# A change to a kernel

A Trainium2 kernel in raw Bass. Each change is traced through the code before it is run; then its result is given, and at the end why.

## The inputs

From the reference program:

~~~python
kernel_name = 'mk_hybrid_d1_jaxref_r8_3cb341'
~~~

The reference program's inputs, by name, type and shape:

~~~text
L0_attn_a_x: float32 [2, 1024, 128]
L0_attn_a_W_q: float32 [1024, 128]
L0_attn_a_W_k: float32 [1024, 128]
L0_attn_a_W_v: float32 [1024, 128]
L0_attn_a_W_o: float32 [128, 1024]
L0_attn_b_W_Iq: float32 [128, 128]
L0_attn_b_W_Ik: float32 [128, 128]
L0_attn_b_W_Iw: float32 [4, 128]
L0_attn_b_gate_bias: float32 [4]
L0_attn_b_head_importance_bias: float32 [16]
L0_attn_b_W_q: float32 [128, 128]
L0_attn_b_W_k: float32 [128, 128]
L0_attn_b_W_v: float32 [128, 128]
L0_attn_b_W_gv: float32 [128, 128]
L0_attn_b_W_go: float32 [128, 128]
L0_attn_b_W_o: float32 [128, 128]
L0_ffn_router_w: float32 [8, 128]
L0_ffn_W1: float32 [8, 128, 512]
L0_ffn_b1: float32 [8, 512]
L0_ffn_W2: float32 [8, 512, 128]
L0_ffn_b2: float32 [8, 128]
~~~

## The kernel

This version passes the check below. Parts that the changes do not touch are left out, as marked.

~~~python
from contextlib import ExitStack
import concourse.bass as bass
import numpy as np
from concourse import mybir
F32 = mybir.dt.float32
BF16 = mybir.dt.bfloat16
I32 = mybir.dt.int32
ALU = mybir.AluOpType
ACT = mybir.ActivationFunctionType
AX_X = mybir.AxisListType.X
P = 128
BATCH, SEQ, D = 2, 1024, 128
TOKENS = BATCH * SEQ
TILES = TOKENS // P
QT = SEQ // P
GROUPS = TILES // 4
# ... lines 17 to 19 left out
HEADS, HD = 16, 8
IDX_HEADS, D_IDX = 4, 32
HPI = HEADS // IDX_HEADS
TOP_ROUNDS = 32 // 8
SINK = 4
ROPE_BASE = 1250
PAIRS = BATCH * IDX_HEADS
SPLITS = 6
Q_PART = [0, 1, 2, 0, 1, 0]
K_PART = [0, 0, 0, 1, 1, 2]
M_ROWS = 2
STACK = M_ROWS + SPLITS * HD
VW = HD + 1
MASKED = -1.0e30
TAKEN = -3.0e38
FUTURE = -2.0e38
FLOOR = -1.0e38
SINK_KEY = 3.0e38
EXPERTS, FF = 8, 512
FC = FF // P
CAP = 320
SLOTS = TOKENS + (EXPERTS - 1) * CAP
# ... lines 42 to 48 stand in the diff
    if w <= 256:
        n = 512 // w
        n = min(n, HPI)
        return [(h, n, 0, w) for h in range(0, HPI, n)]
    return [(h, 1, c, min(512, w - c)) for h in range(HPI) for c in range(0, w, 512)]
MX_BASE = [0]
KB_BASE = [0]
# ... lines 56 to 61 stand in the diff
ETILE = []
_n = 0
for _g in EGROUPS:
    ETILE.append(_n)
    _n += len(_g[2])
GTILES = _n
class Banks:
    def __init__(self, ready, freed):
        self.ready, self.freed = ready, freed
        self.index, self.engine, self.nth, self.count = {}, [], [], {"act": 0, "dve": 0}
    def add(self, key, engine):
        self.index[key] = len(self.engine)
# ... lines 74 to 85 left out
def hybrid_block(nc, x, Wq_a, Wk_a, Wv_a, Wo_a, W_Iq, W_Ik, gate_bias, W_q, W_k, W_v, W_gv, W_go, W_o,
                 router_w, W1, b1, W2, b2, rope_cos, rope_sin, out):
    with ExitStack() as ctx:
        def sb(name, shape, dt=F32):
            return ctx.enter_context(nc.sbuf_tensor(name, shape, dt))
        def sem(name):
            return ctx.enter_context(nc.semaphore(name))
        def dram(name, shape, dt=F32):
            return nc.dram_tensor(name, shape, dt, kind="Internal").ap()
        PS = ctx.enter_context(nc.psum_tensor("PS", [P, 8, 512], F32))
        ident = sb("ident", [P, P])
        ident_b = sb("ident_b", [P, P], BF16)
        ident4_b = sb("ident4_b", [P, HPI, P], BF16)
# ... lines 99 to 103 left out
        X = sb("X", [P, TILES, D])
        XN = sb("XN", [P, TILES, D])
        XNT = sb("XNT", [P, TOKENS])
# ... lines 107 to 117 left out
        b1T = sb("b1T", [P, EXPERTS * FC])
        b2r = sb("b2r", [1, EXPERTS * D])
        gbr = sb("gbr", [1, PAIRS])
        neg_gb = sb("neg_gb", [P, PAIRS])
        W1s = sb("W1s", [P, EXPERTS, FF])
# ... lines 123 to 129 stand in the diff
        XG = arena[:, 0:GTILES * D].rearrange("p (j d) -> p j d", d=D)
        XGT = [arena[:, 4736 + 512 * i:4736 + 512 * (i + 1)] for i in range(2)]
        H = [arena[:, 5760 + 2048 * i:5760 + 2048 * (i + 1)].rearrange("p (f n) -> p f n", f=FC) for i in range(2)]
# ... lines 133 to 150 stand in the diff
        SG = [sb(f"SG{i}", [P, D]) for i in range(2)]
        rcos = arena[:, 0:1024]
        rsin = arena[:, 1024:2048]
# ... lines 154 to 160 stand in the diff
        rden = sb("rden", [P, HPI])
        lg = sb("lg", [P, TILES, EXPERTS])
        r8a = sb("r8a", [P, TILES, EXPERTS])
        r8b = sb("r8b", [P, TILES, EXPERTS])
        ex = sb("ex", [P, TILES, EXPERTS])
# ... lines 166 to 177 left out
        x_loaded = sem("x_loaded")
        wa_loaded = [sem(f"wa_loaded{i}") for i in range(4)]
        small_loaded = sem("small_loaded")
        experts_loaded = sem("experts_loaded")
        consts_set = sem("consts_set")
        pool_step = sem("pool_step")
        arena_zeroed = sem("arena_zeroed")
        slots_zeroed = sem("slots_zeroed")
        ps_ready = sem("ps_ready")
        act_freed, dve_freed = sem("act_freed"), sem("dve_freed")
        var_ready, std_ready, xn_ready, xnT_ready = sem("var_ready"), sem("std_ready"), sem("xn_ready"), sem("xnT_ready")
        dve_step = sem("dve_step")
        prepared = sem("prepared")
        g_ready, u_ready, m_ready = sem("g_ready"), sem("u_ready"), sem("m_ready")
        logit_ready, exp_ready, onehot_ready, skey_ready, kr_ready, pos_ready = (
            sem("logit_ready"), sem("exp_ready"), sem("onehot_ready"), sem("skey_ready"), sem("kr_ready"), sem("pos_ready"))
        scattered = sem("scattered")
        group_loaded = [sem(f"group_loaded{g}") for g in range(len(EGROUPS))]
        xgT_ready, h_ready, y_ready, y_stored, gathered = (
            sem("xgT_ready"), sem("h_ready"), sem("y_ready"), sem("y_stored"), sem("gathered"))
        idx_ready, idx_stored = sem("idx_ready"), sem("idx_stored")
        rope_loaded, parts_ready = sem("rope_loaded"), sem("parts_ready")
# ... lines 200 to 206 stand in the diff
            sem("mx_ready"), sem("mx_read"), sem("mh_ready"), sem("mt_ready"), sem("mrow_ready"))
# ... lines 208 to 217 stand in the diff
        for k in PREP:
            bk.add(k, "act")
        def plan_xt(k):
            for g in range(GROUPS):
                bk.add(("xT", k, g), "act")
        def plan_residual(k):
            for g in range(GROUPS):
                bk.add(("res", k, g), "dve")
        def plan_ffn(f):
            bk.add(("logits", f), "dve")
            bk.add(("counts", f), "dve")
            for g in range(GROUPS):
# ... lines 230 to 251 left out
        for o in range(2):
            for c in range(GROUPS):
# ... lines 254 to 260 left out
        plan_residual(1)
        plan_xt(4)
        plan_ffn(1)
        Y_STORES = 16 * sum(1 + (rows[-1] < P) for _, _, rows in EGROUPS)
        LN_AT = {0: 0, 1: 1, 2: 2, 4: 3}
# ... lines 266 to 283 stand in the diff
                n, o, part, par = k
                if isinstance(n, int):
                    return parts_by_pair[n, o, part, :, par].rearrange("a d t -> d a t")
                return parts_by_pair[bass.ds(n, 1), o, part, :, par].rearrange("n a d t -> d (n a) t")
        class Idx:
            def __getitem__(self, k):
# ... lines 290 to 292 left out
                return idx_by_pair[o, bass.ds(n, 1)].rearrange("n d t -> (n d) t")
        part_n, idx_n = Parts(), Idx()
        parts_by_pair = dram("parts_by_pair", [PAIRS, 2, 3, 2, 2, HD, SEQ], BF16)
        idx_by_pair = dram("idx_by_pair", [2, PAIRS, D_IDX, SEQ])
        @block.sync
        def _(sp):
# ... lines 299 to 316 left out
            sp.dma_start(XS[0:whole * P, :].rearrange("(p j) d -> p (j d)", p=P),
                         arena[:, 8192:8192 + whole * D]).then_inc(slots_zeroed, 16)
            sp.dma_start(XS[whole * P:SLOTS, :], arena[0:SLOTS - whole * P, 8192:8192 + D]).then_inc(slots_zeroed, 16)
# ... lines 320 to 340 left out
            for o in range(2):
                sp.wait_ge(idx_ready, GROUPS * (o + 1))
# ... lines 343 to 345 left out
            for o in range(2):
                for c in range(GROUPS):
                    i = GROUPS * o + c
                    b, t0 = c // 2, (c % 2) * 512
                    sp.wait_ge(parts_ready, i + 1)
                    for a in range(3):
                        for hi in range(IDX_HEADS):
                            sp.dma_start(parts_by_pair[b * IDX_HEADS + hi, o, a].rearrange("a b d t -> (a b d) t")
                                         [:, t0:t0 + 512], parts[i % 2][32 * hi:32 * hi + 32, a, :]
                                         ).then_inc(parts_stored[i % 2], 16)
            for i in range(2):
                sp.wait_ge(parts_stored[i], 16 * 12 * GROUPS)
            sp.wait_ge(idx_stored, 16 * 4)
            sp.wait_ge(v_ready, TILES)
# ... lines 360 to 385 stand in the diff
                sp.wait_ge(res_ready, g + 1)
                sp.dma_start(ot[:, 4 * g:4 * g + 4, :], X[:, 4 * g:4 * g + 4, :]).then_inc(out_stored, 16)
            sp.wait_ge(out_stored, 16 * GROUPS)
        @block.gpsimd
        def _(pool):
            steps = [0]
            def step(ins):
                steps[0] += 1
                ins.then_inc(pool_step, 1)
            def settle():
                pool.wait_ge(pool_step, steps[0])
            step(pool.memset(ones[:, :], 1.0))
# ... lines 398 to 414 left out
            pool.sem_inc(consts_set, 1)
            pool.memset(arena[:, 8192:8192 + SLOTS // P * D], 0.0).then_inc(arena_zeroed, 1)
# ... lines 417 to 420 left out
            pool.sem_inc(consts_set, 1)
            def move_tokens(f):
# ... lines 423 to 425 left out
                for t in range(TILES):
                    pool.indirect_dma_start(out=XS[:, :], out_offset=bass.IndirectOffsetOnAxis(ap=pos[:, t:t + 1], axis=0),
                                            in_=XN[:, t, :], in_offset=None).then_inc(scattered, 16)
                pool.wait_ge(y_stored, Y_STORES * (f + 1))
                pool.wait_ge(scattered, 16 * TILES * (f + 1))
                for t in range(TILES):
                    pool.indirect_dma_start(out=XN[:, t, :], out_offset=None, in_=YS[:, :],
# ... lines 433 to 442 stand in the diff
                step(pool.memset(KS[s][0:M_ROWS, :, :], 1.0))
# ... lines 444 to 457 stand in the diff
                    pool.affine_select(out=kv[:, w - P:w], in_=kv[:, w - P:w], pattern=[[-1, P]], compare_op=ALU.is_ge,
                                       fill=FUTURE, base=0, channel_multiplier=1).then_inc(key_step, 1)
                    pool.wait_ge(key_step, 3 * j + 2)
                    pool.memset(kv[:, 0:SINK], SINK_KEY).then_inc(key_step, 1)
# ... lines 462 to 484 stand in the diff
                pool.wait_ge(iter_go, it + 1)
                pool.sem_inc(iter_seen, 1)
            move_tokens(1)
        @block.scalar
        def _(act):
            def copy_out(key, dst, src, done, func=ACT.Copy, **kw):
                act.activation(dst, src, func, **kw).then_inc(done, 1)
            for i in range(2):
                k = bk.read(act, f"wbT{i}")
                src = PS[:, k, :].rearrange("p (a d) -> p a d", d=P)
                act.copy(wbT[:, 4 * i:4 * i + 4, :], src).then_inc(prepared, 1)
                if i == 0:
                    for o in range(2):
                        pr = src[:, 2 + o, :].rearrange("p (c r) -> p c r", r=2)
                        dw = wswT[:, o, :].rearrange("p (c r) -> p c r", r=2)
                        act.copy(dw[:, :, 0], pr[:, :, 1]).then_inc(prepared, 1)
                        act.copy(dw[:, :, 1], pr[:, :, 0]).then_inc(prepared, 1)
# ... lines 502 to 504 left out
                act.sem_inc(act_freed, 1)
            k = bk.read(act, "small")
            act.copy(rwT[:, :], PS[:, k, 0:EXPERTS]).then_inc(prepared, 1)
            act.copy(b1T[:, :], PS[:, k, 64:64 + EXPERTS * FC]).then_inc(prepared, 1)
            act.mul(neg_gb[:, :], PS[:, k, 128:128 + PAIRS], -1.0).then_inc(prepared, 1)
            act.wait_ge(prepared, 9)
            act.sem_inc(act_freed, 1)
            for i in range(2):
                k = bk.read(act, f"woT{i}")
                act.copy(wo_t[:, 4 * i:4 * i + 4, :], PS[:, k, :].rearrange("p (a d) -> p a d", d=P)).then_inc(act_freed, 1)
            for j, name in enumerate(("AT", "C")):
                for i in range(4):
                    k = bk.read(act, f"{name}{i}")
                    act.copy(big[:, j, 512 * i:512 * i + 512], PS[:, k, :]).then_inc(act_freed, 1)
            def transposed(k):
                if k in (0, 1, 2, 4):
# ... lines 521 to 523 left out
                    act.activation(std[:, :], meanvar[:, :, 1], ACT.Sqrt, bias=eps[:, 0:1]).then_inc(std_ready, 1)
                if k == 3:
                    act.wait_ge(xn_ready, TILES * (k + 1))
                for g in range(GROUPS):
                    b = bk.read(act, ("xT", k, g))
                    act.copy(XNT[:, 512 * g:512 * g + 512], PS[:, b, :]).then_inc(act_freed, 1)
            transposed(0)
            for b in range(BATCH):
                k = bk.read(act, ("G", b))
                act.copy(G[:, b, :], PS[:, k, 0:P]).then_inc(act_freed, 1)
                for i in range(4):
# ... lines 535 to 537 left out
                    act.copy(big[:, 2, 512 * i:512 * i + 512], PS[:, k, :]).then_inc(act_freed, 1)
                k = bk.read(act, ("M", b))
                act.mul(M[:, b, :], PS[:, k, 0:P], DK_A ** -0.5).then_inc(act_freed, 1)
            def ffn(f):
                act.wait_ge(logit_ready, f + 1)
                act.activation(ex[:, :, :], r8a[:, :, :], ACT.Exp).then_inc(exp_ready, 1)
                if f == 0:
                    act.wait_ge(slots_zeroed, 32)
                for g in range(GROUPS):
                    k = bk.read(act, ("keyrow", f, g))
                    act.copy(KR[:, 512 * g:512 * g + 512], PS[:, k, :]).then_inc(act_freed, 1)
                for g, (e, s0, rows) in enumerate(EGROUPS):
                    n = sum(rows)
                    for c in range(1, FC, 2):
# ... lines 552 to 554 left out
                        act.activation(H[g % 2][:, c, 0:n], PS[:, k, 0:n], ACT.Relu,
                                       bias=b1T[:, FC * e + c:FC * e + c + 1]).then_inc(act_freed, 1)
# ... lines 557 to 560 left out
                    act.copy(XG[:, j:j + full, :], y[:, 0:full, :]).then_inc(h_ready, 1)
                    if rows[-1] < P:
                        act.copy(XG[0:rows[-1], j + full, :], y[0:rows[-1], full, :]).then_inc(h_ready, 1)
                    h_count[0] += 1 + (rows[-1] < P)
                    act.wait_ge(h_ready, h_count[0])
                    act.sem_inc(act_freed, 1)
                    act.sem_inc(y_ready, 1)
# ... lines 568 to 571 left out
            for o in range(2):
                for c in range(GROUPS):
                    k = bk.read(act, ("idx", o, c))
                    act.copy(big[:, o, 512 * c:512 * c + 512], PS[:, k, :]).then_inc(idx_ready, 1)
                    act.wait_ge(idx_ready, GROUPS * o + c + 1)
                    act.sem_inc(act_freed, 1)
            act.wait_ge(idx_stored, 64)
            for t in range(TILES):
                k = bk.read(act, ("vg", t))
                act.activation(GO[:, t, :], PS[:, k, 256:384], ACT.Sigmoid).then_inc(sg_ready, 1)
                if t >= 2:
# ... lines 583 to 628 stand in the diff
                act.wait_ge(key_ready, NU)
                act.wait_ge(ft_ready, NU)
                act.sem_inc(iter_done, 1)
                act.wait_ge(iter_go, it + 1)
                act.sem_inc(iter_seen, 1)
# ... lines 634 to 637 left out
        def _(pe):
            def mm(out_, lhsT, rhs, start=True, stop=True):
                return pe.matmul(out_, lhsT, rhs, start=start, stop=stop, skip_group_check=True)
# ... lines 641 to 650 left out
            mm(PS[:, k, 128:128 + PAIRS], ones[0:1, :], gbr[:, :]).then_inc(ps_ready, 1)
# ... lines 652 to 659 left out
            for name in ("AT", "C"):
                if name == "C":
                    pe.wait_ge(act_freed, bk.nth[bk.index["woT1"]])
                for i in range(4):
                    par, c0 = i // 2, 4 * (i % 2)
# ... lines 665 to 677 left out
            def after_act(key):
                pe.wait_ge(act_freed, bk.nth[bk.index[key]])
# ... lines 680 to 705 left out
            def ffn(f, k_ln):
# ... lines 707 to 713 left out
                mm(PS[:, k, 0:2 * P], ones[:, :], og[:, :, :, :].rearrange("p a t e -> p (a t e)")).then_inc(ps_ready, 1)
# ... lines 715 to 731 left out
                for g, (e, s0, rows) in enumerate(EGROUPS):
                    n = sum(rows)
                    after_dve(("gx", f, g))
                    for c in range(FC):
                        k = bk.fill(pe, ("h", f, g, c))
                        mm(PS[:, k, 0:n], W1s[:, e, P * c:P * c + P], XGT[g % 2][:, 0:n]).then_inc(ps_ready, 1)
# ... lines 738 to 751 left out
            for o in range(2):
                for c in range(GROUPS):
                    after_act(("xT", 2, c))
                    k = bk.fill(pe, ("idx", o, c))
                    mm(PS[:, k, :], wbT[:, o, :], XNT[:, 512 * c:512 * c + 512]).then_inc(ps_ready, 1)
            for o in range(2):
                for c in range(GROUPS):
                    for name, w in (("rope", wbT[:, 2 + o, :]), ("ropesw", wswT[:, o, :])):
                        k = bk.fill(pe, (name, o, c))
                        mm(PS[:, k, :], w, XNT[:, 512 * c:512 * c + 512]).then_inc(ps_ready, 1)
            for t in range(TILES):
                k = bk.fill(pe, ("vg", t))
# ... lines 764 to 774 stand in the diff
                    for c in range(0, w, 512):
# ... lines 776 to 850 stand in the diff
                pe.wait_ge(o_ready, NU)
                pe.sem_inc(iter_done, 1)
                pe.wait_ge(iter_go, it + 1)
                pe.sem_inc(iter_seen, 1)
            transposes(3)
            for g in range(GROUPS):
                after_act(("xT", 3, g))
                k = bk.fill(pe, ("res", 1, g))
                for a in range(4):
                    t = 4 * g + a
                    ins = mm(PS[:, k, P * a:P * a + P], XNT[:, P * t:P * t + P], wbT[:, 7, :])
# ... lines 862 to 865 left out
        def _(dve):
            steps = [0]
            def step(ins):
                steps[0] += 1
                ins.then_inc(dve_step, 1)
# ... lines 871 to 875 left out
            def layer_norm(k):
# ... lines 877 to 887 left out
                for t in range(TILES):
                    dve.tensor_scalar(XN[:, t, :], X[:, t, :], meanvar[:, t, 0:1], rstd[:, t:t + 1],
                                      ALU.subtract, ALU.mult).then_inc(xn_ready, 1)
            def residual(k):
# ... lines 892 to 895 left out
                dve.wait_ge(dve_freed, bk.nth[bk.index[("res", k, GROUPS - 1)]])
# ... lines 897 to 903 left out
            def ffn(f):
# ... lines 905 to 907 left out
                best, e_m8, prob, pw, rin, dropped, base, over = (r1[:, i, :] for i in range(8))
# ... lines 909 to 972 left out
                for g in range(GROUPS):
                    xs = X[:, 4 * g:4 * g + 4, :]
                    ins = dve.tensor_tensor(xs, xs, XN[:, 4 * g:4 * g + 4, :], ALU.add)
# ... lines 976 to 988 left out
            for o in range(2):
                for c in range(GROUPS):
# ... lines 991 to 993 left out
                    dve.tensor_tensor(rt[0], PS[:, k, :], rcos[:, cols], ALU.mult).then_inc(dve_freed, 1)
                    k = bk.read(dve, ("ropesw", o, c))
                    dve.tensor_tensor(rt[1], PS[:, k, :], rsin[:, cols], ALU.mult).then_inc(dve_freed, 1)
                    dve.wait_ge(dve_freed, bk.nth[bk.index[("ropesw", o, c)]])
                    do(dve.tensor_tensor(rt[0], rt[0], rt[1], ALU.add))
                    if i >= 2:
                        dve.wait_ge(parts_stored[i % 2], 16 * 12 * (i // 2))
                    pt = parts[i % 2]
                    do(dve.tensor_copy(pt[:, 0, :], rt[0]))
                    do(dve.tensor_tensor(rt[0], rt[0], pt[:, 0, :], ALU.subtract))
                    do(dve.tensor_copy(pt[:, 1, :], rt[0]))
                    dve.tensor_tensor(pt[:, 2, :], rt[0], pt[:, 1, :], ALU.subtract).then_inc(parts_ready, 1)
                    dve.wait_ge(parts_ready, i + 1)
            dve.wait_ge(consts_set, 2)
            for t in range(TILES):
                k = bk.read(dve, ("vg", t))
                dve.wait_ge(sg_ready, 2 * t + 2)
                b, kb = t // QT, t % QT
                dve.tensor_tensor(VALL[:, b * IDX_HEADS:(b + 1) * IDX_HEADS, kb, :, 0:HD],
                                  PS[:, k, 0:P].rearrange("p (n h d) -> p n h d", n=IDX_HEADS, h=HPI),
                                  SG[t % 2][:, :].rearrange("p (n h d) -> p n h d", n=IDX_HEADS, h=HPI),
# ... lines 1015 to 1076 stand in the diff
                dve.sem_inc(iter_seen, 1)
            dve.wait_ge(sg_ready, 2 * TILES)
            for t in range(TILES):
                b, kb = t // QT, t % QT
                dve.tensor_tensor(XN[:, t, :].rearrange("p (n c) -> p n c", n=IDX_HEADS),
                                  OALL[:, b * IDX_HEADS:(b + 1) * IDX_HEADS, kb, :],
                                  GO[:, t, :].rearrange("p (n c) -> p n c", n=IDX_HEADS), ALU.mult).then_inc(xn_ready, 1)
# ... lines 1084 to 1113 left out
~~~

## The check

Each version is built for the chip and then run in the instruction-level simulator with its race detector on. The run must end, and the outputs must be finite and agree with the reference within bounds. A version can fail by a data race, a semaphore race, a deadlock, NaN or inf, wrong values, a read of memory that it has not written, or a refusal by the build. The simulator fills memory that was never written with NaN and refuses most reads of bytes that still belong to an earlier tile.

## Change 1, to the kernel above

~~~diff
--- before.py
+++ after.py
@@ -42,7 +42,7 @@
 EROWS = 2 * P
 EREST = CAP - EROWS
 ORDER = [0, 2, 4, 6, 7, 5, 3, 1]
-UNITS = [(s, qt) for s in range(2) for qt in ORDER]
+UNITS = [(hi, qt) for hi in range(IDX_HEADS) for qt in ORDER]
 NU = len(UNITS)
 def max_items(qt):
     w = P * (qt + 1)
@@ -56,6 +56,11 @@
 for _s, _qt in UNITS:
     MX_BASE.append(MX_BASE[-1] + len(max_items(_qt)))
     KB_BASE.append(KB_BASE[-1] + _qt + 1)
+AHEAD = 2
+LAG_BIAS, LAG_MAX, LAG_PV, LAG_OUT = 1, 2, 3, 4
+SLOTS8 = 2 * TOP_ROUNDS
+def share(items, slots, r):
+    return items[len(items) * r // slots:len(items) * (r + 1) // slots] if r < slots else []
 EGROUPS = [(0, 512 * g, [P] * 4) for g in range(4)] + [
     (e, TOKENS + (e - 1) * CAP, [P, P, EREST]) for e in range(1, EXPERTS)]
 EGROUPS = EGROUPS[4:] + EGROUPS[:4]
@@ -123,7 +128,7 @@
         W2s = sb("W2s", [P, EXPERTS, FC, D])
         G = sb("G", [P, BATCH, P])
         M = sb("M", [P, BATCH, P])
-        arena = sb("arena", [P, 13952])
+        arena = sb("arena", [P, 14848])
         wa = [arena[:, 1024 * i:1024 * (i + 1)].rearrange("p (c d) -> p c d", d=P) for i in range(4)]
         wb = arena[:, 4096:5120].rearrange("p (c d) -> p c d", d=P)
         wo_t = arena[:, 5120:6144].rearrange("p (c d) -> p c d", d=P)
@@ -133,18 +138,18 @@
         KR = arena[:, 9856:9856 + 2048]
         junk = arena[:, 11904:11904 + 2048]
         EXPK = [arena[:, 1024 * i:1024 * (i + 1)] for i in range(2)]
-        KEY = [arena[:, 2048 + 1024 * i:2048 + 1024 * (i + 1)] for i in range(2)]
-        PROB = [arena[:, 4096 + 512 * i:4096 + 512 * (i + 1)] for i in range(3)]
-        BIAS = [arena[:, 5632 + 512 * i:5632 + 512 * (i + 1)].bitcast(BF16) for i in range(4)]
-        KS = [arena[:, 7680 + 1024 * i:7680 + 1024 * (i + 1)].bitcast(BF16)
+        KEY = [arena[:, 2048 + 1024 * i:2048 + 1024 * (i + 1)] for i in range(3)]
+        PROB = [arena[:, 5120 + 512 * i:5120 + 512 * (i + 1)] for i in range(3)]
+        BIAS = [arena[:, 6656 + 512 * i:6656 + 512 * (i + 1)].bitcast(BF16) for i in range(4)]
+        KS = [arena[:, 8704 + 1024 * i:8704 + 1024 * (i + 1)].bitcast(BF16)
               .rearrange("p (a n) -> p a n", a=2) for i in range(2)]
-        QS = [arena[:, 9728 + 2048 * i:9728 + 2048 * (i + 1)].bitcast(BF16)
-              .rearrange("p (a b n) -> p a b n", a=2, b=2) for i in range(2)]
+        QSw = [arena[:, 10752 + 2048 * i:10752 + 2048 * (i + 1)] for i in range(2)]
+        QS = [v.bitcast(BF16).rearrange("p (a b n) -> p a b n", a=2, b=2) for v in QSw]
         IQ = [big[0:D_IDX, 1, 1024 * i:1024 * (i + 1)] for i in range(2)]
         IK = [big[0:D_IDX, 2, 1024 * i:1024 * (i + 1)] for i in range(2)]
-        OT = [sb(f"OT{i}", [HPI * VW, 512]) for i in range(2)]
+        OT = [sb(f"OT{i}", [P, P]) for i in range(2)]
         VA = [sb(f"VA{i}", [P, QT * HPI * VW]) for i in range(2)]
-        OST = [sb(f"OST{i}", [P, QT, HPI * HD]) for i in range(2)]
+        OST = [sb(f"OST{i}", [P, QT, HPI * HD]) for i in range(IDX_HEADS)]
         VALL = sb("VALL", [P, PAIRS, QT, HPI, VW])
         OALL = XNT[:, :].rearrange("p (n t c) -> p n t c", n=PAIRS, t=QT)
         GO = big[:, 0, :].rearrange("p (t d) -> p t d", d=D)
@@ -154,7 +159,7 @@
         rt = [arena[:, 2048 + 512 * i:2048 + 512 * (i + 1)] for i in range(4)]
         parts = [arena[:, 4096 + 768 * i:4096 + 768 * (i + 1)].bitcast(BF16)
                  .rearrange("p (a n) -> p a n", a=3) for i in range(2)]
-        top8 = [sb(f"top8_{i}", [P, 8]) for i in range(2)]
+        top8 = sb("top8", [P, 8])
         mx = sb("mx", [P, 2, HPI])
         negm = sb("negm", [P, HPI])
         mh = [sb(f"mh{i}", [P, 2, P], BF16) for i in range(2)]
@@ -200,7 +205,8 @@
         parts_stored = [sem(f"parts_stored{i}") for i in range(2)]
         sg_ready, v_ready = sem("sg_ready"), sem("v_ready")
         zero_rows_set, stack_ready = sem("zero_rows_set"), sem("stack_ready")
-        staged = [sem(f"staged{s}") for s in range(2)]
+        staged_idx = [sem(f"staged_idx{s}") for s in range(2)]
+        staged_qkv = [sem(f"staged_qkv{s}") for s in range(2)]
         ld_ready, expk_ready, nexp_ready, key_ready, top_step, bias_ready = (
             sem("ld_ready"), sem("expk_ready"), sem("nexp_ready"), sem("key_ready"), sem("top_step"), sem("bias_ready"))
         mx_ready, mx_read, mh_ready, mt_ready, mrow_ready = (
@@ -208,10 +214,11 @@
         key_step, bias_step, mx_step = sem("key_step"), sem("bias_step"), sem("mx_step")
         st_ready, prob_ready, pv_step, ot_ready, ft_ready, fin_step, o_ready = (
             sem("st_ready"), sem("prob_ready"), sem("pv_step"), sem("ot_ready"), sem("ft_ready"), sem("fin_step"), sem("o_ready"))
+        o_stored = sem("o_stored")
         LOOP_SEMS = [ld_ready, expk_ready, nexp_ready, key_ready, top_step, bias_ready, mx_ready, mx_read, mh_ready,
                      mt_ready, mrow_ready, key_step, bias_step, mx_step, st_ready, prob_ready, pv_step, ot_ready, ft_ready,
-                     fin_step, o_ready]
-        o_stored, iter_done, iter_seen, iter_go = sem("o_stored"), sem("iter_done"), sem("iter_seen"), sem("iter_go")
+                     fin_step, o_ready, o_stored]
+        iter_done, iter_seen, iter_go = sem("iter_done"), sem("iter_seen"), sem("iter_go")
         res_ready, out_stored = sem("res_ready"), sem("out_stored")
         bk = Banks(ps_ready, {"act": act_freed, "dve": dve_freed})
         PREP = ["wbT0", "wbT1", "small", "woT0", "woT1"] + [f"AT{i}" for i in range(4)] + [f"C{i}" for i in range(4)]
@@ -266,18 +273,18 @@
         block = ctx.enter_context(nc.Block())
         def stage_pair(sp, s, n):
             for o, dst in ((0, IQ[s]), (1, IK[s])):
-                sp.dma_start(dst, idx_n[o, n]).then_inc(staged[s], 16)
+                sp.dma_start(dst, idx_n[o, n]).then_inc(staged_idx[s], 16)
             for i in range(SPLITS):
                 for par in range(2):
                     r = 64 * par + M_ROWS + HD * i
-                    sp.dma_start(QS[s][r:r + HD, :, par, :], part_n[n, 0, Q_PART[i], par]).then_inc(staged[s], 16)
-                    sp.dma_start(KS[s][r:r + HD, :, :], part_n[n, 1, K_PART[i], par]).then_inc(staged[s], 16)
+                    sp.dma_start(QS[s][r:r + HD, :, par, :], part_n[n, 0, Q_PART[i], par]).then_inc(staged_qkv[s], 16)
+                    sp.dma_start(KS[s][r:r + HD, :, :], part_n[n, 1, K_PART[i], par]).then_inc(staged_qkv[s], 16)
             for par in range(2):
                 r = 64 * par
-                sp.dma_start(QS[s][r:r + M_ROWS, :, par, :], QS[s][r:r + M_ROWS, :, 1 - par, :]).then_inc(staged[s], 16)
+                sp.dma_start(QS[s][r:r + M_ROWS, :, par, :], QS[s][r:r + M_ROWS, :, 1 - par, :]).then_inc(staged_qkv[s], 16)
             nv = QT * HPI * VW
-            sp.dma_start(VA[s][:, :], VALLf[:, bass.ds(nv * n, nv)]).then_inc(staged[s], 16)
-        STAGE_DMAS = 2 + 4 * SPLITS + 2 + 1
+            sp.dma_start(VA[s][:, :], VALLf[:, bass.ds(nv * n, nv)]).then_inc(staged_qkv[s], 16)
+        IDX_DMAS, QKV_DMAS = 2, 4 * SPLITS + 2 + 1
         VALLf = VALL[:, :, :, :, :].rearrange("p n t h v -> p (n t h v)")
         class Parts:
             def __getitem__(self, k):
@@ -360,26 +367,25 @@
             sp.wait_ge(stack_ready, 1)
             stage_pair(sp, 0, 0)
             def iteration(it, last):
-                stage_pair(sp, 1, 2 * it + 1)
-                if not last:
-                    sp.wait_ge(pv_step, KB_BASE[NU // 2])
-                    sp.wait_ge(ft_ready, NU // 2)
-                    stage_pair(sp, 0, 2 * it + 2)
-                for s in range(2):
-                    sp.wait_ge(o_ready, NU // 2 * (s + 1))
-                    n = 2 * it + s
-                    sp.dma_start(XNT[:, bass.ds(256 * n, 256)],
-                             OST[s][:, :, :].rearrange("p t c -> p (t c)")).then_inc(o_stored, 16)
+                n0 = IDX_HEADS * it
+                stage_pair(sp, 1, n0 + 1)
+                for hi in range(IDX_HEADS):
+                    if hi < 2 or (hi == 2 and not last):
+                        sp.wait_ge(pv_step, KB_BASE[QT * (hi + 1)] * HPI)
+                        stage_pair(sp, hi % 2, n0 + hi + 2)
+                for hi in range(IDX_HEADS):
+                    sp.wait_ge(o_ready, QT * (hi + 1))
+                    sp.dma_start(XNT[:, bass.ds(256 * (n0 + hi), 256)], OST[hi][:, :, :].rearrange("p t c -> p (t c)")
+                                 ).then_inc(o_stored, 16)
+                sp.wait_ge(o_stored, 16 * IDX_HEADS)
                 sp.wait_ge(iter_done, 4 * it + 4)
-                sp.sem_inc(iter_seen, 1)
-                sp.wait_ge(o_stored, 32 * it + 32)
                 sp.sem_inc(iter_seen, 1)
                 for s_ in LOOP_SEMS:
                     sp.sem_clear(s_)
                 sp.sem_inc(iter_go, 1)
-            with sp.Fori(0, PAIRS // 2 - 1) as it:
+            with sp.Fori(0, BATCH - 1) as it:
                 iteration(it, False)
-            iteration(PAIRS // 2 - 1, True)
+            iteration(BATCH - 1, True)
             ffn_io(1)
             ot = out.rearrange("b (t p) d -> p (b t) d", p=P)
             for g in range(GROUPS):
@@ -433,10 +439,8 @@
                                             in_offset=bass.IndirectOffsetOnAxis(ap=pos[:, t:t + 1], axis=0)
                                             ).then_inc(gathered, 16)
             move_tokens(0)
-            for i in range(2):
-                pool.wait_ge(parts_stored[i], 16 * 12 * GROUPS)
             for s in range(2):
-                step(pool.memset(arena[:, 9728 + 2048 * s:9728 + 2048 * (s + 1)], 0.0))
+                step(pool.memset(QSw[s], 0.0))
                 step(pool.memset(KS[s][:, :, :], 0.0))
             settle()
             for s in range(2):
@@ -444,14 +448,14 @@
                 step(pool.memset(KS[s][64:64 + M_ROWS, :, :], 1.0))
             settle()
             pool.sem_inc(stack_ready, 1)
-            with pool.Fori(0, PAIRS // 2) as it:
+            with pool.Fori(0, BATCH) as it:
                 def key(j):
-                    s, qt = UNITS[j]
+                    hi, qt = UNITS[j]
                     w = P * (qt + 1)
-                    kv = KEY[j % 2]
+                    kv = KEY[j % 3]
                     pool.wait_ge(nexp_ready, j + 1)
-                    if j >= 2:
-                        pool.wait_ge(bias_ready, j - 1)
+                    if j >= 3:
+                        pool.wait_ge(bias_ready, j - 2)
                     pool.tensor_scalar(kv[:, 0:w], EXPK[j % 2][:, 0:w], FLOOR, 1.0, ALU.max, ALU.subtract
                                        ).then_inc(key_step, 1)
                     pool.wait_ge(key_step, 3 * j + 1)
@@ -462,23 +466,23 @@
                     pool.wait_ge(key_step, 3 * j + 3)
                     pool.sem_inc(key_ready, 1)
                 def bias(j):
-                    s, qt = UNITS[j]
+                    hi, qt = UNITS[j]
                     w = P * (qt + 1)
                     pool.wait_ge(top_step, 2 * TOP_ROUNDS * (j + 1))
                     if j >= 4:
                         pool.wait_ge(st_ready, KB_BASE[j - 3])
-                    ins = pool.tensor_scalar(BIAS[j % 4][:, 0:w], KEY[j % 2][:, 0:w], TAKEN, MASKED, ALU.is_gt, ALU.mult)
+                    ins = pool.tensor_scalar(BIAS[j % 4][:, 0:w], KEY[j % 3][:, 0:w], TAKEN, MASKED, ALU.is_gt, ALU.mult)
                     if qt == 0:
                         ins.then_inc(bias_step, 1)
-                        pool.wait_ge(bias_step, 1 + s)
+                        pool.wait_ge(bias_step, 1 + hi)
                         ins = pool.affine_select(out=BIAS[j % 4][:, 0:P], in_=BIAS[j % 4][:, 0:P], pattern=[[-1, P]],
                                                  compare_op=ALU.is_ge, fill=MASKED, base=0, channel_multiplier=1)
                     ins.then_inc(bias_ready, 1)
-                key(0)
-                for j in range(NU):
-                    if j + 1 < NU:
-                        key(j + 1)
-                    bias(j)
+                for j in range(-AHEAD, NU + LAG_BIAS):
+                    if 0 <= j - LAG_BIAS:
+                        bias(j - LAG_BIAS)
+                    if j + AHEAD < NU:
+                        key(j + AHEAD)
                 pool.wait_ge(bias_ready, NU)
                 pool.wait_ge(st_ready, KB_BASE[NU])
                 pool.sem_inc(iter_done, 1)
@@ -583,46 +587,48 @@
                     act.wait_ge(v_ready, t - 1)
                 act.activation(SG[t % 2][:, :], PS[:, k, 128:256], ACT.Sigmoid).then_inc(sg_ready, 1)
             act.wait_ge(dve_freed, loop_free["dve"])
-            act.wait_ge(stack_ready, 1)
-            with act.Fori(0, PAIRS // 2) as it:
+            with act.Fori(0, BATCH) as it:
                 def expk(j):
-                    s, qt = UNITS[j]
+                    hi, qt = UNITS[j]
                     w = P * (qt + 1)
                     act.wait_ge(ld_ready, j + 1)
                     if j >= 2:
                         act.wait_ge(key_ready, j - 1)
                     act.activation(EXPK[j % 2][:, 0:w], PS[:, 0:2, :].rearrange("p a n -> p (a n)")[:, 0:w],
-                                   ACT.Exp, bias=neg_gb[:, bass.ds(2 * it + s, 1)], scale=-1.0).then_inc(expk_ready, 1)
+                                   ACT.Exp, bias=neg_gb[:, hi:hi + 1], scale=-1.0).then_inc(expk_ready, 1)
                     act.wait_ge(expk_ready, j + 1)
                     act.mul(EXPK[j % 2][:, 0:w], EXPK[j % 2][:, 0:w], -1.0).then_inc(nexp_ready, 1)
-                def probs(j):
-                    s, qt = UNITS[j]
-                    for kb in range(qt + 1):
-                        n = KB_BASE[j] + kb
-                        act.wait_ge(st_ready, n + 1)
-                        if n >= 3:
-                            act.wait_ge(pv_step, n - 2)
-                        act.activation(PROB[n % 3], PS[:, 4 + n % 2, :], ACT.Exp, scale=HD ** -0.5).then_inc(prob_ready, 1)
-                    act.wait_ge(pv_step, KB_BASE[j + 1])
+                def prob(j, kb):
+                    n = KB_BASE[j] + kb
+                    act.wait_ge(st_ready, n + 1)
+                    if n >= 3:
+                        act.wait_ge(pv_step, HPI * (n - 2))
+                    act.activation(PROB[n % 3], PS[:, 4 + n % 2, :], ACT.Exp, scale=HD ** -0.5).then_inc(prob_ready, 1)
+                def take_output(j):
+                    act.wait_ge(pv_step, HPI * KB_BASE[j + 1])
                     if j >= 2:
                         act.wait_ge(ft_ready, j - 1)
-                    act.copy(OT[j % 2][:, :], PS[0:HPI * VW, 6, :]).then_inc(ot_ready, 1)
+                    act.copy(OT[j % 2][:, :], PS[:, 6, 0:P]).then_inc(ot_ready, 1)
                 def mrows(j):
-                    s, qt = UNITS[j]
+                    hi, qt = UNITS[j]
                     act.wait_ge(mt_ready, j + 1)
                     mt = PS[:, 7, 0:P].bitcast(BF16).rearrange("p (a q) -> p a q", a=2)
                     for par in range(2):
                         r = 64 * par
-                        act.copy(QS[s][r:r + M_ROWS, :, par, qt * P:(qt + 1) * P], mt[r:r + M_ROWS, :, :]
+                        act.copy(QS[hi % 2][r:r + M_ROWS, :, par, qt * P:(qt + 1) * P], mt[r:r + M_ROWS, :, :]
                                  ).then_inc(mrow_ready, 1)
-                expk(0)
-                for j in range(NU + 2):
-                    if j + 1 < NU:
-                        expk(j + 1)
-                    if 2 <= j:
-                        probs(j - 2)
-                    if 1 <= j <= NU:
-                        mrows(j - 1)
+                for j in range(-AHEAD, NU + LAG_PV):
+                    u = j - LAG_PV
+                    for r in range(SLOTS8):
+                        if u >= 0:
+                            for kb in share(range(UNITS[u][1] + 1), SLOTS8, r):
+                                prob(u, kb)
+                        if r == 4 and j + AHEAD < NU:
+                            expk(j + AHEAD)
+                    if u >= 0:
+                        take_output(u)
+                    if 0 <= j - LAG_MAX < NU:
+                        mrows(j - LAG_MAX)
                 act.wait_ge(ot_ready, NU)
                 act.wait_ge(mrow_ready, 2 * NU)
                 act.wait_ge(prob_ready, KB_BASE[NU])
@@ -764,11 +770,16 @@
                 mm(PS[:, k, 0:384], XNT[:, P * t:P * t + P], wbT[:, 4:7, :]).then_inc(ps_ready, 1)
             pe.wait_ge(act_freed, loop_free["act"])
             pe.wait_ge(dve_freed, loop_free["dve"])
-            with pe.Fori(0, PAIRS // 2) as it:
+            pe.wait_ge(stack_ready, 1)
+            mm(PS[:, 6, 0:P], QSw[0][:, 0:P], ident[:, :])
+            with pe.Fori(0, BATCH) as it:
+                def loads(hi):
+                    return 2 * it + (hi // 2 + 1)
                 def indexer(j):
-                    s, qt = UNITS[j]
-                    if j in (0, NU // 2):
-                        pe.wait_ge(staged[s], 16 * STAGE_DMAS * it + 16 * STAGE_DMAS)
+                    hi, qt = UNITS[j]
+                    s = hi % 2
+                    if j % QT == 0:
+                        pe.wait_ge(staged_idx[s], 16 * IDX_DMAS * loads(hi))
                     if j >= 1:
                         pe.wait_ge(expk_ready, j)
                     w = P * (qt + 1)
@@ -776,75 +787,79 @@
                         n = min(512, w - c)
                         ins = mm(PS[:, c // 512, 0:n], IQ[s][:, qt * P:(qt + 1) * P], IK[s][:, c:c + n])
                     ins.then_inc(ld_ready, 1)
-                def maximum(j):
-                    s, qt = UNITS[j]
-                    pe.wait_ge(bias_ready, j + 1)
+                def maximum(j, i, h0, nh, c, w):
+                    hi, qt = UNITS[j]
                     q0 = qt * P
-                    for i, (h0, nh, c, w) in enumerate(max_items(qt)):
-                        n = MX_BASE[j] + i
-                        if n >= 2:
-                            pe.wait_ge(mx_read, n - 1)
-                        for h in range(h0, h0 + nh):
-                            o_ = PS[:, 2 + n % 2, (h - h0) * w:(h - h0 + 1) * w]
-                            mm(o_, ident_b[:, :], BIAS[j % 4][:, c:c + w], True, False)
-                            ins = mm(o_, QS[s][:, h // 2, h % 2, q0:q0 + P], KS[s][:, h // 2, c:c + w], False, True)
-                        ins.then_inc(mx_ready, 1)
+                    n = MX_BASE[j] + i
+                    if i == 0:
+                        pe.wait_ge(bias_ready, j + 1)
+                        if j % QT == 0:
+                            pe.wait_ge(staged_qkv[hi % 2], 16 * QKV_DMAS * loads(hi))
+                    if n >= 2:
+                        pe.wait_ge(mx_read, n - 1)
+                    for h in range(h0, h0 + nh):
+                        o_ = PS[:, 2 + n % 2, (h - h0) * w:(h - h0 + 1) * w]
+                        mm(o_, ident_b[:, :], BIAS[j % 4][:, c:c + w], True, False)
+                        ins = mm(o_, QS[hi % 2][:, h // 2, h % 2, q0:q0 + P], KS[hi % 2][:, h // 2, c:c + w], False, True)
+                    ins.then_inc(mx_ready, 1)
                 def max_rows(j):
                     pe.wait_ge(mh_ready, 2 * (j + 1))
-                    if j >= 1:
-                        pe.wait_ge(mrow_ready, 2 * j)
                     if j >= 2:
                         pe.wait_ge(o_ready, j - 1)
                     mt = PS[:, 7, 0:P].bitcast(BF16).rearrange("p (a q) -> p a q", a=2)
                     for a in range(2):
                         ins = pe.transpose(mt[:, a, :], mh[j % 2][:, a, :], ident_b[:, :])
                     ins.then_inc(mt_ready, 1)
-                def attend(j):
-                    s, qt = UNITS[j]
+                def scores(j, kb):
+                    hi, qt = UNITS[j]
                     q0 = qt * P
-                    pe.wait_ge(mrow_ready, 2 * (j + 1))
-                    if j >= 1:
+                    if kb == 0:
+                        pe.wait_ge(mrow_ready, 2 * (j + 1))
+                    n = KB_BASE[j] + kb
+                    if n >= 2:
+                        pe.wait_ge(prob_ready, n - 1)
+                    bank = 4 + n % 2
+                    mm(PS[:, bank, :], BIAS[j % 4][:, kb * P:(kb + 1) * P],
+                       ident4_b[:, :, :].rearrange("p a q -> p (a q)"), True, False)
+                    for a in range(2):
+                        ins = mm(PS[:, bank, 256 * a:256 * a + 256], KS[hi % 2][:, a, kb * P:(kb + 1) * P],
+                                 QS[hi % 2][:, a, :, q0:q0 + P], False, True)
+                    ins.then_inc(st_ready, 1)
+                def values(j, kb):
+                    hi, qt = UNITS[j]
+                    n = KB_BASE[j] + kb
+                    if kb == 0 and j >= 1:
                         pe.wait_ge(ot_ready, j)
-                    def scores(kb):
-                        n = KB_BASE[j] + kb
-                        if n >= 2:
-                            pe.wait_ge(prob_ready, n - 1)
-                        bank = 4 + n % 2
-                        mm(PS[:, bank, :], BIAS[j % 4][:, kb * P:(kb + 1) * P],
-                           ident4_b[:, :, :].rearrange("p a q -> p (a q)"), True, False)
-                        for a in range(2):
-                            ins = mm(PS[:, bank, 256 * a:256 * a + 256], KS[s][:, a, kb * P:(kb + 1) * P],
-                                     QS[s][:, a, :, q0:q0 + P], False, True)
-                        ins.then_inc(st_ready, 1)
-                    scores(0)
-                    for kb in range(qt + 1):
-                        if kb < qt:
-                            scores(kb + 1)
-                        n = KB_BASE[j] + kb
-                        pe.wait_ge(prob_ready, n + 1)
-                        mm(PS[0:HPI * VW, 6, :], VA[s][:, kb * HPI * VW:(kb + 1) * HPI * VW], PROB[n % 3],
+                    pe.wait_ge(prob_ready, n + 1)
+                    for h in range(HPI):
+                        v0 = (kb * HPI + h) * VW
+                        mm(PS[32 * h:32 * h + VW, 6, 0:P], VA[hi % 2][:, v0:v0 + VW], PROB[n % 3][:, P * h:P * h + P],
                            kb == 0, kb == qt).then_inc(pv_step, 1)
                 def finish(j):
                     pe.wait_ge(ot_ready, j + 1)
                     pe.wait_ge(mrow_ready, 2 * min(j + 2, NU))
                     if j >= 1:
                         pe.wait_ge(o_ready, j)
-                    for h in range(HPI):
-                        ins = pe.transpose(PS[:, 7, 128 + HPI * VW * h:128 + HPI * VW * (h + 1)],
-                                           OT[j % 2][:, P * h:P * h + P], ident[0:HPI * VW, 0:HPI * VW])
-                    ins.then_inc(ft_ready, 1)
-                indexer(0)
-                for j in range(NU + 2):
-                    if j + 1 < NU:
-                        indexer(j + 1)
-                    if 1 <= j <= NU:
-                        maximum(j - 1)
-                    if 2 <= j:
-                        attend(j - 2)
-                    if 1 <= j <= NU:
-                        max_rows(j - 1)
-                    if 2 <= j:
-                        finish(j - 2)
+                    pe.transpose(PS[:, 7, 128:256], OT[j % 2][:, :], ident[:, :]).then_inc(ft_ready, 1)
+                for j in range(-AHEAD, NU + LAG_OUT):
+                    if 0 <= j - LAG_OUT:
+                        finish(j - LAG_OUT)
+                    m, u = j - LAG_MAX, j - LAG_PV
+                    items = list(enumerate(max_items(UNITS[m][1]))) if 0 <= m < NU else []
+                    blocks = range(UNITS[u][1] + 1) if 0 <= u < NU else range(0)
+                    for r in range(SLOTS8):
+                        for i, item in share(items, 5, r):
+                            maximum(m, i, *item)
+                        for kb in share(blocks, SLOTS8, r):
+                            scores(u, kb)
+                            if kb:
+                                values(u, kb - 1)
+                        if r == 3 and j + AHEAD < NU:
+                            indexer(j + AHEAD)
+                    if blocks:
+                        values(u, blocks[-1])
+                    if items:
+                        max_rows(m)
                 pe.wait_ge(ft_ready, NU)
                 pe.wait_ge(expk_ready, NU)
                 pe.wait_ge(mx_read, MX_BASE[NU])
@@ -1015,62 +1030,71 @@
                                   ALU.mult).then_inc(v_ready, 1)
                 dve.wait_ge(v_ready, t + 1)
                 dve.sem_inc(dve_freed, 1)
-            with dve.Fori(0, PAIRS // 2) as it:
-                def top(j):
-                    s, qt = UNITS[j]
-                    w = P * (qt + 1)
-                    kv = KEY[j % 2][:, 0:w]
-                    dve.wait_ge(key_ready, j + 1)
-                    for r in range(TOP_ROUNDS):
-                        n = 2 * TOP_ROUNDS * j + 2 * r
-                        if n:
-                            dve.wait_ge(top_step, n)
-                        dve.max(top8[0][:, :], kv).then_inc(top_step, 1)
-                        dve.wait_ge(top_step, n + 1)
-                        dve.match_replace(kv, top8[0][:, :], kv, TAKEN).then_inc(top_step, 1)
-                def maxima(j):
-                    s, qt = UNITS[j]
-                    n0 = MX_BASE[j]
-                    items = max_items(qt)
-                    if j >= 1:
+            with dve.Fori(0, BATCH) as it:
+                def top(j, r):
+                    hi, qt = UNITS[j]
+                    kv = KEY[j % 3][:, 0:P * (qt + 1)]
+                    if r == 0:
+                        dve.wait_ge(key_ready, j + 1)
+                    n = 2 * TOP_ROUNDS * j + r
+                    if n:
+                        dve.wait_ge(top_step, n)
+                    if r % 2 == 0:
+                        dve.max(top8[:, :], kv).then_inc(top_step, 1)
+                    else:
+                        dve.match_replace(kv, top8[:, :], kv, TAKEN).then_inc(top_step, 1)
+                def row_max(j, i, h0, nh, c, w):
+                    n = MX_BASE[j] + i
+                    dve.wait_ge(mx_ready, n + 1)
+                    if i == 0 and j >= 1:
                         dve.wait_ge(mx_step, 3 * j)
-                    for i, (h0, nh, c, w) in enumerate(items):
-                        dve.wait_ge(mx_ready, n0 + i + 1)
-                        dve.tensor_reduce(mx[:, c // 512, h0:h0 + nh],
-                                          PS[:, 2 + (n0 + i) % 2, 0:nh * w].rearrange("p (h k) -> p h k", h=nh),
-                                          AX_X, ALU.max, negate=True).then_inc(mx_read, 1)
-                    dve.wait_ge(mx_read, n0 + len(items))
-                    if P * (qt + 1) > 512:
-                        dve.tensor_tensor(negm[:, :], mx[:, 0, :], mx[:, 1, :], ALU.min).then_inc(mx_step, 1)
-                    else:
-                        dve.tensor_copy(negm[:, :], mx[:, 0, :]).then_inc(mx_step, 1)
-                    dve.wait_ge(mx_step, 3 * j + 1)
+                    dve.tensor_reduce(mx[:, c // 512, h0:h0 + nh],
+                                      PS[:, 2 + n % 2, 0:nh * w].rearrange("p (h k) -> p h k", h=nh),
+                                      AX_X, ALU.max, negate=True).then_inc(mx_read, 1)
+                def max_parts(j, part):
                     hl = mh[j % 2][:, :, :].rearrange("p a (b c) -> p a b c", b=2)
                     nm = negm[:, :].rearrange("p (a b) -> p a b", a=2)
-                    if j >= 2:
-                        dve.wait_ge(mt_ready, j - 1)
-                    dve.tensor_copy(hl[:, :, :, 0], nm).then_inc(mx_step, 1)
-                    dve.wait_ge(mx_step, 3 * j + 2)
-                    dve.tensor_tensor(hl[:, :, :, 1], nm, hl[:, :, :, 0], ALU.subtract).then_inc(mx_step, 1)
-                    dve.wait_ge(mx_step, 3 * j + 3)
-                    dve.sem_inc(mh_ready, 2)
-                def outputs(j):
-                    s, qt = UNITS[j]
-                    dve.wait_ge(ft_ready, j + 1)
-                    ft = PS[:, 7, 128:128 + HPI * (HPI * VW + VW)].rearrange("p (h c) -> p h c", h=HPI)
-                    dve.reciprocal(rden[:, :], ft[:, :, HD]).then_inc(fin_step, 1)
-                    dve.wait_ge(fin_step, j + 1)
-                    dve.tensor_tensor(OST[s][:, qt, :].rearrange("p (h d) -> p h d", h=HPI), ft[:, :, 0:HD],
-                                      rden[:, :].unsqueeze(2).to_broadcast([P, HPI, HD]), ALU.mult).then_inc(o_ready, 1)
-                for j in range(NU + 2):
-                    if j < NU:
-                        top(j)
-                    if 1 <= j <= NU:
-                        maxima(j - 1)
-                    if 2 <= j:
-                        outputs(j - 2)
-                        if j - 2 < NU - 1:
-                            dve.wait_ge(o_ready, j - 1)
+                    if part == 0:
+                        dve.wait_ge(mx_read, MX_BASE[j + 1])
+                        if P * (UNITS[j][1] + 1) > 512:
+                            ins = dve.tensor_tensor(negm[:, :], mx[:, 0, :], mx[:, 1, :], ALU.min)
+                        else:
+                            ins = dve.tensor_copy(negm[:, :], mx[:, 0, :])
+                        ins.then_inc(mx_step, 1)
+                        return
+                    dve.wait_ge(mx_step, 3 * j + part)
+                    if part == 1:
+                        if j >= 2:
+                            dve.wait_ge(mt_ready, j - 1)
+                        dve.tensor_copy(hl[:, :, :, 0], nm).then_inc(mx_step, 1)
+                    else:
+                        dve.tensor_tensor(hl[:, :, :, 1], nm, hl[:, :, :, 0], ALU.subtract).then_inc(mx_step, 1)
+                        dve.wait_ge(mx_step, 3 * j + 3)
+                        dve.sem_inc(mh_ready, 2)
+                def outputs(j, part):
+                    hi, qt = UNITS[j]
+                    ft = PS[:, 7, 128:256].rearrange("p (h c) -> p h c", h=HPI)
+                    if part == 0:
+                        dve.wait_ge(ft_ready, j + 1)
+                        if j:
+                            dve.wait_ge(o_ready, j)
+                        dve.reciprocal(rden[:, :], ft[:, :, HD]).then_inc(fin_step, 1)
+                    else:
+                        dve.wait_ge(fin_step, j + 1)
+                        dve.tensor_tensor(OST[hi][:, qt, :].rearrange("p (h d) -> p h d", h=HPI), ft[:, :, 0:HD],
+                                          rden[:, :].unsqueeze(2).to_broadcast([P, HPI, HD]), ALU.mult).then_inc(o_ready, 1)
+                for j in range(NU + LAG_OUT):
+                    m = j - LAG_MAX
+                    items = list(enumerate(max_items(UNITS[m][1]))) if 0 <= m < NU else []
+                    for r in range(SLOTS8):
+                        if j < NU:
+                            top(j, r)
+                        if r in (1, 2) and j >= LAG_OUT:
+                            outputs(j - LAG_OUT, r - 1)
+                        for i, item in share(items, 5, r):
+                            row_max(m, i, *item)
+                        if r >= 5 and items:
+                            max_parts(m, r - 5)
                 dve.wait_ge(o_ready, NU)
                 dve.sem_inc(iter_done, 1)
                 dve.wait_ge(iter_go, it + 1)
~~~

### Trace

1. The hunks, in order:
- `UNITS` becomes 4 heads × 8 query tiles, so `NU` is 32. New constants `AHEAD`, `LAG_*`, `SLOTS8` = 8, and `share`.
- The arena grows to 14848 words; `KEY` has 3 buffers; PROB, BIAS, KS and QS move; new name `QSw`.
- `OT` becomes [P, P], `OST` has 4 buffers, `top8` one.
- `staged` splits into `staged_idx` and `staged_qkv`; `o_stored` joins `LOOP_SEMS`.
- SP: `stage_pair` counts, loop over batches, stores per head.
- Pool: `parts_stored` waits dropped, memsets through `QSw`, key/bias order changed.
- ACT: `stack_ready` wait dropped, `prob`, `take_output`, interleaving.
- PE: new `stack_ready` wait, a matmul into bank 6 ahead of the loop, PV split over four quadrants, one full transpose in `finish`.
- DVE: slotted `top`, `row_max`, `max_parts`, `outputs`.

2. Layout. KEY is 2048..5120, PROB 5120..6656, BIAS 6656..8704, KS 8704..10752, QSw 10752..14848. These are disjoint and end exactly at the arena's size. SBUF growth is +3584 (arena) − 3072 (OT) + 2048 (OST) − 32 = 2528 bytes per partition. The total cannot be formed, since many allocations are left out.

3. Dropped `parts_stored` waits before the memsets: is anything in 8704..14848 still in use? `parts` is 4096..5632 and `rt` 2048..4096, both outside. H, KR and junk of the first FFN reach into it. `move_tokens(0)` waits `y_stored` and `scattered` first, so the H reads and the `pos` work lie behind it on the printed lines.

4. Staging counts. `QKV_DMAS` = 4·6 + 2 + 1 = 27. Slot 0 receives load 1 before the loop, load 2 after hi=0, load 3 (next batch) after hi=2. `loads(hi)` = 2·it + hi//2 + 1 gives 1, 1, 2, 2, then 3 at the next batch. SP waits `pv_step` ≥ 4·`KB_BASE[8]` = 144 before reusing slot 0. PE issued the indexer, maximum and scores of those units before the last PV, and matmuls complete in program order by the Trainium skill's TensorE page. Reuse closes.

5. The new matmul before the loop. PE has `pe.wait_ge(stack_ready, 1)` and then `mm(PS[:, 6, 0:P], QSw[0][:, 0:P], ident[:, :])`. It is meant to fill rows 9..31 of each quadrant of bank 6 with zeros, because `take_output` reads all 128 partitions. Source bytes: 128 fp32 words, that is bf16 elements 0..255 of each partition, which is QS[0] with a=0, b=0, n=0..255. Pool's memset of the whole `QSw[0]` precedes `stack_ready`, so the bytes are written.

Who writes them next? SP has `sp.wait_ge(stack_ready, 1)` followed directly by `stage_pair(sp, 0, 0)`. With par=0, i=0, r=2 it issues `sp.dma_start(QS[s][r:r + HD, :, par, :], ...)`: rows 2..9, both a, b=0, all n. Through i=5 it covers rows 2..49. Elements a=0, b=0, n=0..255 of those rows are exactly what the matmul reads.

6. Does anything order that read before the DMA write? The matmul carries no `.then_inc`. Between its `stack_ready` wait and those DMAs SP waits on nothing else; the first later wait is on `pv_step`, after both `stage_pair(sp, 0, 0)` and `stage_pair(sp, 1, n0 + 1)`. In the other direction PE first waits on `staged_qkv[0]` inside `maximum(0, 0, ...)`, after the matmul. Both sides are released by the same increment from Pool. The SP queue and PE are independent; two small index DMAs issued ahead of the QS ones give likely time, not order, and the Trainium skill's DMA page says the completion semaphore is the ordering an author has. The read and the write are unordered: a race on SBUF. Values would probably stay finite, since bf16 pairs read as fp32 land in rows mostly unused or overwritten, so the race itself is the fault.

7. Bank 6 PV: `mm(PS[32 * h:32 * h + VW, 6, 0:P], ...)` with h=0..3 starts at partitions 0, 32, 64, 96, all legal column tiles. Four groups are open at once in one bank but in different quadrants; the PSUM page makes those independent. The reader waits `pv_step` ≥ 4·`KB_BASE[j+1]`, and values(j+1, 0) waits `ot_ready` ≥ j+1. Closed.

8. Bank 7: `max_rows` lost its `mrow_ready` wait. At index 10, `scores(7, 0)` waits `mrow_ready` ≥ 16 before `max_rows(8)` runs, the same value. `max_rows(8)` waits `o_ready` ≥ 7, so outputs 0..6 are read. `finish(6)` waits `mrow_ready` ≥ 16, so mrows(7) is done reading. Closed.

9. KEY ring: key(3) at Pool index 1 follows bias(0) and waits `bias_ready` ≥ 1; the slot is free. bias(4) waits `st_ready` ≥ `KB_BASE[1]`. The one `top8` is serialised by `top_step` ≥ n in each half step. `mx` is reused after `mx_step` ≥ 3j, `rden` after `o_ready` ≥ j.

10. Deadlock at index 10: PE needs expk(11) from ACT index 9, bias(8) from Pool index 9, mrows(7) from ACT index 9. ACT expk(12) in slot 4 needs indexer(12), which PE issues in slot 3 after scores of slots up to 3. DVE's max parts sit in slots 5..7, after all PE maxima of slots 0..4. Index 35 only finishes unit 31. No cycle appears.

11. Loop end: SP waits `o_stored` ≥ 64 and `iter_done` ≥ 4·it+4 before clearing; each printed engine waits its last counts first. Removing one `iter_seen` increment on SP meets no printed waiter. Closed.

12. Weighing: the scheduling changes and bank sharing hold. The one fault is the zeroing matmul's read of `QSw[0]` against the first staged query DMA, unordered on every schedule and reached just before the loop. The forecast is a data race; the doubt is only whether the detector needs the accesses close in time.

Verdict before the run: it fails with a data race (chance of passing: 17 in 100).

### Result

The version failed with a data race.

~~~text
RaceCondition: Single-core race (core 0)
WRITE(arena) without proper synchronization with prior op READ(arena) which is PE instruction #511, but this WRITE is only synchronized with PE instructions through #510. The current op is SDMA packets on HWDGE queue of SP (qSPDynamicHW) engines 0,1,2,3,4,5,6,7 (#163 on engine 0).
Prior Instruction I-3354 :  PE Matmult wait:S[stack_ready]>=1 out=[dt.float32@PS_set+3072:[[4096, 128], [1, 128]]] in=[dt.float32@ident_set:[[128, 128], [1, 128]], dt.float32@arena_set+10752:[[14848, 128], [1, 128]]] start_tensor_calc=True stop_tensor_calc=True tile_size=(128, 128) tile_position=(0, 0) 
Current Instruction I-244 :  SP DMACopy out=[dt.bfloat16@arena_set+80896:[[29696, 8], [2048, 2], [1, 1024]]] in=[dt.bfloat16@parts_by_pair_set:[[1024, 8], [16384, 2], [1, 1024]]] queue=qSPDynamicHW mode=Copy oob_is_err=True cce_op=AluOpType.bypass single_packet=False ant_dge_precooked=True  update:S[staged_qkv0]+=16
~~~

## Trying a fix

Steps 5 and 6 of the trace found it. The READ, PE #511, is the matmul of `QSw[0][:, 0:P]` at arena+10752; the WRITE at bf16 80896, row length 29696, is rows 2..9 of `QS[0]`, one word column in: 80896 = 2·29696 + 21504, and 21504 = 2·10752.

~~~diff
--- before.py
+++ after.py
@@ -365,5 +365,5 @@
             sp.wait_ge(idx_stored, 16 * 4)
             sp.wait_ge(v_ready, TILES)
-            sp.wait_ge(stack_ready, 1)
+            sp.wait_ge(stack_ready, 2)
             stage_pair(sp, 0, 0)
             def iteration(it, last):
@@ -772,5 +772,5 @@
             pe.wait_ge(dve_freed, loop_free["dve"])
             pe.wait_ge(stack_ready, 1)
-            mm(PS[:, 6, 0:P], QSw[0][:, 0:P], ident[:, :])
+            mm(PS[:, 6, 0:P], QSw[0][:, 0:P], ident[:, :]).then_inc(stack_ready, 1)
             with pe.Fori(0, BATCH) as it:
                 def loads(hi):
~~~

Count 2 needs Pool's increment and the matmul's own completion, so every staged write to `QS[0]` follows the read. PE still waits for 1, and its increment comes after that wait, so the count is unambiguous. PE reaches the matmul through waits on earlier ACT and DVE work, which need no loop staging, so no cycle appears. The remaining risk is a fault the early stop hid, such as the read of bank 6 rows 9..31 or a slot count. Chance of passing: 77 in 100.

The patched version passed the check.

The run confirms that the named race is gone and shows no second fault; the patched version was not run on a chip. The patch cures the fault. It orders a little more than it must: the first index and key loads now wait for the matmul too, though they never touch what it reads. One phrase of the cause is false: "one word column in". Since 21504 = 2·10752, the write starts at the first word of `QS[0]`.

## Why change 1 failed

The rule that decides the case is the message's: a write must be synchronized with the prior read of the same bytes. The same increment from Pool, for which both sides wait, orders each behind Pool, and neither behind the other.

Before the change the matmul that reads `QSw[0]` ahead of the loop was not there. PE first read `QS[0]` behind its wait on `staged[0]`, and the copy out of bank 6 took `PS[0:HPI * VW, 6, :]`, all of it rows that the PV matmul writes.

On a chip the order is missing too, but harm is unlikely (not run). The words read are finite bf16 pairs. `PS[32 * h:32 * h + VW, 6, 0:P]` is overwritten at `kb == 0`, and `ft[:, :, 0:HD]` and `ft[:, :, HD]` skip the remaining rows.

The trace in hindsight. The forecast before the first run was right, and steps 5 and 6 decided it.

False in step 5: "are exactly what the matmul reads". It reads all 128 partitions; of the bytes it reads, the query DMAs write only rows 2 to 49 (those with par 1 write b=1, outside the read), and the `M_ROWS` DMA with par 0 writes rows 0 and 1.

Step 6 stands: `lhsT` is transposed, so partition n lands in column n of every output row, and each of those rows is either overwritten at `kb == 0` or skipped by `ft`.

The other recounted numbers hold: 2528 bytes, 27 DMAs, 144, 16 and 64. Step 3 rested on left-out FFN lines. Steps 7 to 11 are consistent with the patched version's pass.

To carry over. When an instruction borrows a staging buffer as a source, check that every later write to the bytes it reads is ordered after its completion, for example by a wait on it or by a chain of other waits, since the same increment releasing both the reader and the writer orders nothing between them.
